# A change to a kernel

A Trainium2 kernel in raw Bass. Each change is traced through the code before it is run; then its result is given, and at the end why.

## The inputs

From the reference program:

~~~python
kernel_name = 'mk_gnn_preln_d2_gnn_r8_2edf58'
~~~

The reference program's inputs, by name, type and shape:

~~~text
x: float32 [12500, 32]
src: int32 [400000]
dst: int32 [400000]
edge_attr_3: float32 [400000, 3]
edge_weight: float32 [400000]
L0_gnn_Wq: float32 [32, 32]
L0_gnn_Wk: float32 [32, 32]
L0_gnn_Wv: float32 [32, 32]
L0_gnn_Wo: float32 [32, 32]
L1_gnn_w1: float32 [1, 64]
L1_gnn_b1: float32 [64]
L1_gnn_w2: float32 [64, 384]
L1_gnn_b2: float32 [384]
~~~

## The kernel

This version passes the check below. Parts that the changes do not touch are left out, as marked.

~~~python
from contextlib import ExitStack
from math import pi, sqrt
import concourse.bass as bass
from concourse import mybir
FP32 = mybir.dt.float32
BF16 = mybir.dt.bfloat16
FP16 = mybir.dt.float16
I32 = mybir.dt.int32
U32 = mybir.dt.uint32
ALU = mybir.AluOpType
ACT = mybir.ActivationFunctionType
AX = mybir.AxisListType
P = 128
NODES, EDGES, D = 12500, 400000, 32
HEADS, DH = 4, 8
BLOCKS = 98
NODES_PAD = P * BLOCKS
GROUP = 4
# ... lines 19 to 21 left out
T = 54
SLOTS = 3132
CHUNKS = SLOTS // T
PAIRS = CHUNKS // 2
EDGES_PAD = P * SLOTS
TRI = 3
SIX = 2 * TRI
PACKS = 3
PACK = T // PACKS
HALF = PACK // 2 * P
PIECE = T * P // 4
TOP = float(1 << 14)
# ... lines 34 to 45 stand in the diff
HC = DH + 1
SUMS = HEADS * HC
HID = 64
VU = 8
JC = 16
COLS = 32
FOLDS = (3, 2, 3) * PACKS
# ... lines 53 to 62 left out
def spread_front(ap, n):
    return ap.rearrange("p (o a) -> p o a", o=1).to_broadcast([ap.shape[0], n, ap.shape[1]])
def chain(engine, done, base=0):
    count = [0]
    def settle():
        engine.wait_ge(done, base + count[0])
    def step(instruction, hold=True):
        count[0] += 1
        instruction.then_inc(done, 1)
        if hold:
            settle()
    step.count, step.settle = count, settle
    return step
def own_block(engine):
    engine.addr_align(alignment=256, offset=0, max_nops=0)
# ... lines 78 to 90 left out
def build_identity(pool, step, ident):
    step(pool.memset(ident[:, :], 0.0))
    step(pool.affine_select(out=ident[:, :], in_=ident[:, :], compare_op=ALU.not_equal, fill=1.0,
                            base=0, pattern=[[-1, P]], channel_multiplier=1))
# ... lines 95 to 104 left out
    step(nc.vector.scalar_tensor_tensor(out=h, in0=h, scalar=0.0, in1=spread(var[:, :], D),
                                        op0=ALU.max, op1=ALU.mult))
def prologue(nc, a, k):
    with ExitStack() as ctx:
        sb = lambda name, shape, dt=FP32: ctx.enter_context(nc.sbuf_tensor(name, shape, dt))
        pb = lambda name, shape, dt=FP32: ctx.enter_context(nc.psum_tensor(name, shape, dt))
        sem = lambda name: ctx.enter_context(nc.semaphore(name))
# ... lines 112 to 114 left out
        zeros = sb("zeros", [P, SLOTS])
# ... lines 116 to 147 left out
        q_filled = sem("q_filled")
        pool_done, vec_done, act_done = sem("pool_done"), sem("vec_done"), sem("act_done")
        consts_ready, root_asked, root_done = sem("consts_ready"), sem("root_asked"), sem("root_done")
        staged, turned, hT_ready, projected, q_out, kv_out = (sem(n) for n in (
            "staged", "turned", "hT_ready", "projected", "q_out", "kv_out"))
        onehots, counted, rows_asked, ends_loaded = (sem(n) for n in ("onehots", "counted", "rows_asked", "ends_loaded"))
        rows_here = [sem(f"rows_here{i}") for i in range(PARTS)]
        first_asked, q_spread, tables, ptr_out, table_asked = (sem(n) for n in (
            "first_asked", "q_spread", "tables", "ptr_out", "table_asked"))
        own_here, qfirst_here, lns = sem("own_here"), sem("qfirst_here"), sem("lns")
        hT_free = sem("hT_free")
        with nc.Block(no_gpsimd_drain=True) as block:
            @block.sync
            def _(sp):
# ... lines 162 to 166 left out
                        sp.dma_start(wqkv[j * D:(j + 1) * D, j, n * D:(n + 1) * D], a[w]).then_inc(w_loaded, 16)
                dst = a["dst"].rearrange("(p s) -> p s", s=SLOTS)
                with nc.allow_non_contiguous_dma(reason="one word per partition"):
# ... lines 170 to 175 stand in the diff
                sp.dma_start(a["q"].rearrange("(p b) c -> p b c", b=BLOCKS), q[:, 0:BLOCKS, :]).then_inc(tables, 16)
                sp.wait_ge(table_asked, 1)
                sp.dma_start(a["ptr"].rearrange("(p b) c -> p b c", b=BLOCKS), pair[:, :, :]).then_inc(ptr_out, 16)
# ... lines 179 to 181 left out
            def _(pool):
                step = chain(pool, pool_done)
                nc.gpsimd.iota(starts_i[:, :], pattern=[[BLOCKS, P + 1]], base=0, channel_multiplier=0).then_inc(consts_ready, 1)
                nc.gpsimd.iota(lows_i[:, :], pattern=[[1, BB]], base=0, channel_multiplier=0).then_inc(consts_ready, 1)
                nc.gpsimd.iota(nid_i[:, :], pattern=[[1, BB]], base=0, channel_multiplier=BLOCKS).then_inc(consts_ready, 1)
                nc.gpsimd.iota(edge_i[:, :], pattern=[[0, 1]], base=0, channel_multiplier=SLOTS).then_inc(consts_ready, 1)
# ... lines 188 to 197 left out
                pool.wait_ge(q_filled, 16 * D)
                pool.wait_ge(q_out, TURNS)
                for b in range(BLOCKS):
                    if b == BLOCKS - 10:
# ... lines 202 to 205 left out
                        nc.gpsimd.indirect_dma_start(own[:, :], None, a["ptr"], mine_at).then_inc(own_here, 16)
                        nc.gpsimd.indirect_dma_start(k["q_first"][:, :], None, a["q"], mine_at).then_inc(qfirst_here, 16)
                    if (b + 1) % PART == 0 or b == 0:
                        pool.wait_ge(first_asked, (b + 1) // PART + 1)
                    nc.gpsimd.indirect_dma_start(
                        a["qexp"], bass.IndirectOffsetOnAxis(ap=first_i[:, b:b + 1].bitcast(U32), axis=0),
                        q[:, b, :], None, bounds_check=EDGES_PAD - 1, oob_is_err=False).then_inc(q_spread, 16)
                pool.wait_ge(q_spread, 16 * BLOCKS)
                pool.wait_ge(qfirst_here, 16)
            @block.scalar
            def _(act):
# ... lines 217 to 223 stand in the diff
                with act.Fori(0, TURNS) as i:
                    act.wait_ge(turned, i + 1)
                    nc.scalar.activation(hT[:, :, :].rearrange("p g n -> p (g n)"),
                                         psT[:, :, :].rearrange("p a n -> p (a n)")[:, 0:BATCH * P],
                                         ACT.Copy).then_inc(hT_ready, 1)
                    act.wait_ge(projected, i + 1)
                    nc.scalar.activation(
                        q[:, bass.ds(i * (BATCH * GROUP), BATCH * GROUP), :].rearrange("p (g j) c -> p g j c", j=GROUP),
                        psM[:, :, 0:GROUP * 3 * D].rearrange("p g (j c) -> p g j c", j=GROUP)[:, :, :, 0:D],
                        ACT.Copy, scale=1.0 / sqrt(DH)).then_inc(q_out, 1)
            @block.tensor
            def _(pe):
                pe.wait_ge(onehots, 1)
                for s in range(SC_):
                    nc.tensor.matmul(psC[:, 0:BB], above[:, s, 0:P], ones[:, :], start=(s == 0), stop=False)
                    last = nc.tensor.matmul(psC[:, 0:BB], here[:, s, :], less[:, s, :], start=False, stop=(s == SC_ - 1))
                last.then_inc(counted, 1)
                pe.wait_ge(w_loaded, 16 * GROUP * 3)
                pe.wait_ge(pool_done, 4)
                with pe.Fori(0, TURNS) as i:
                    pe.wait_ge(staged, i + 1)
                    for g in range(BATCH):
                        last = nc.tensor.transpose(psT[:, (g * P) // 512, (g * P) % 512:(g * P) % 512 + P],
# ... lines 247 to 249 left out
                    for g in range(BATCH):
                        last = nc.tensor.matmul(psM[:, g, 0:GROUP * 3 * D], hT[:, g, :],
# ... lines 252 to 254 left out
            def _(vec):
# ... lines 256 to 288 left out
                for g in range(PARTS):
# ... lines 290 to 295 left out
                    lo, hi, at = ptr[:, part_lo:part_hi], ptr[:, part_lo + 1:part_hi + 1], slice(part_lo, part_hi)
# ... lines 297 to 301 left out
                lo, hi = ptr[:, 0:BLOCKS], ptr[:, 1:BB]
# ... lines 303 to 322 left out
def attention(nc, a, k):
    with ExitStack() as ctx:
        sb = lambda name, shape, dt=FP32: ctx.enter_context(nc.sbuf_tensor(name, shape, dt))
        sem = lambda name: ctx.enter_context(nc.semaphore(name))
        T1 = T + 1
        src_i = [sb(f"src_i{b}", [P, T], I32) for b in range(2)]
# ... lines 329 to 332 left out
        same = sb("same", [P, T1])
# ... lines 334 to 336 left out
        psQ, psD = (ctx.enter_context(nc.psum_tensor(n, [P, 2048], FP32)) for n in ("psQ", "psD"))
# ... lines 338 to 348 left out
        frame = [sb(f"frame_out{b}", [P, T, 9]) for b in range(2)]
        sgn, inv, xy = sb("sgn", [P, T]), sb("inv", [P, T]), sb("xy", [P, T])
        zrow = sb("zrow", [2, STATE])
        w1, b1, scale = sb("w1", [P, 1]), sb("b1", [P, 1]), sb("scale", [P, 1])
# ... lines 353 to 357 left out
        src_loaded, dst_loaded, attr_loaded, q_loaded, kv_here, stored = (
            [sem(f"{n}{b}") for b in range(2)] for n in ("src_loaded", "dst_loaded", "attr_loaded", "q_loaded", "kv_here", "stored"))
        kv_free, dst_free, attr_free, q_free = (sem(n) for n in ("kv_free", "dst_free", "attr_free", "q_free"))
        flags_ready, spread_ready, q_scanned, exps_asked, exps_ready = (sem(n) for n in (
            "flags_ready", "spread_ready", "q_scanned", "exps_asked", "exps_ready"))
        sums_ready, sums_copied, rn_asked, rn_ready = (sem(n) for n in ("sums_ready", "sums_copied", "rn_asked", "rn_ready"))
        frame_ready, frame_free = sem("frame_ready"), sem("frame_free")
# ... lines 365 to 368 left out
        vec_done, zrow_set, chunk_begun = sem("vec_done2"), sem("zrow_set"), sem("chunk_begun")
        edges = lambda name: a[name].rearrange("(p s) -> p s", s=SLOTS)
        with nc.Block(no_gpsimd_drain=True) as block:
            @block.sync
            def _(sp):
                base = a["dst_ext"]
                before = base[0:EDGES_PAD].rearrange("(p s) -> p s", s=SLOTS)
# ... lines 376 to 436 left out
            def _(pe):
                pe.wait_ge(scale_steps, 1)
                for j in range(3):
                    turn = nc.tensor.matmul(psD[0:1, j * P:(j + 1) * P], tops[:, j:j + 1], k["ident"][:, :], start=True, stop=True)
# ... lines 441 to 487 left out
            def _(vec):
# ... lines 489 to 522 left out
                with vec.Fori(0, PAIRS) as i:
                    step = chain(vec, vec_done, base + i * (2 * steps))
                    for b in range(2):
# ... lines 526 to 536 left out
                        step(v.tensor_copy(k["same"][:, bass.ds(i * 2 + b, 1), :].rearrange("p c t -> p (c t)"), same[:, :]))
# ... lines 538 to 561 left out
                        flat = lambda x: x[:, :, :].rearrange("p c t -> p (c t)")
# ... lines 563 to 589 left out
def node_attention(nc, a, k):
    with ExitStack() as ctx:
        sb = lambda name, shape, dt=FP32: ctx.enter_context(nc.sbuf_tensor(name, shape, dt))
        pb = lambda name, shape, dt=FP32: ctx.enter_context(nc.psum_tensor(name, shape, dt))
        sem = lambda name: ctx.enter_context(nc.semaphore(name))
        per_turn = BATCH * GROUP
        blocks_of = lambda i: min(per_turn, BLOCKS - i * per_turn)
        tail = sb("tail", [P, 3, SUMS])
        rows = sb("rows", [SUMS, 3, P])
# ... lines 599 to 615 left out
        wo_loaded, tail_ready, turned, rows_ready, ex_asked, ex_done, carry_ready, carry_back = (sem(n) for n in (
# ... lines 617 to 621 left out
        vec_done, pool_done = sem("vec_done3"), sem("pool_done3")
        with nc.Block(no_gpsimd_drain=True) as block:
# ... lines 624 to 663 left out
            def _(pe):
                pe.wait_ge(tail_ready, 1)
                for n in range(3):
                    last = nc.tensor.transpose(psA[0:SUMS, n, :], tail[:, n, :], ident[:, :])
# ... lines 668 to 672 left out
                for i in range(TURNS):
                    pe.wait_ge(staged, i + 1)
                    for g in range(BATCH):
                        last = nc.tensor.transpose(psT[:, g // 4, (g % 4) * P:(g % 4 + 1) * P], stage[:, g, :], ident[:, :])
                    last.then_inc(stage_turned, 1)
                    pe.wait_ge(hT_ready, i + 1)
                    for g in range(BATCH):
                        last = nc.tensor.matmul(psM[:, g // 4, (g % 4) * P:(g % 4 + 1) * P], hT[:, g, :],
# ... lines 681 to 683 left out
            def _(vec):
# ... lines 685 to 720 left out
                for i in range(TURNS):
# ... lines 722 to 737 left out
                    step(v.tensor_copy(turned_hs[:, at, 0:VU], hs[:, at, 0:VU]))
                    step(v.tensor_copy(turned_hs[:, at, VU:D].rearrange("p b (i u) -> p b u i", i=3),
                                       hs[:, at, VU:D].rearrange("p b (u i) -> p b u i", i=3)))
                    vec.sem_inc(h_ready, 1)
def tensor_product(nc, a, k):
    with ExitStack() as ctx:
# ... lines 744 to 750 stand in the diff
        whigh, wlow = sb("whigh", [P, 384], FP16), sb("wlow", [P, 384], FP16)
# ... lines 752 to 777 stand in the diff
            "radial_ready", "prod_done", "prod_ready", "sum_ready", "sum_free"))
        ops_copied, turned_ready, turned_copied, ops_free, flags_ready, red_free, scanned, run_copied = (sem(n) for n in (
            "ops_copied", "turned_ready", "turned_copied", "ops_free", "flags_ready4", "red_free", "scanned", "run_copied"))
        seeded, vec_done, chunk_begun = sem("seeded"), sem("vec_done4"), sem("chunk_begun4")
        with nc.Block(no_gpsimd_drain=True) as block:
            @block.sync
            def _(sp):
                sources = a["src"].rearrange("(p s) -> p s", s=SLOTS)
                frames = a["frame"].rearrange("(p s) c -> p (s c)", s=SLOTS)
                def load_src(b, at):
                    sp.dma_start(src_i[b][:, :], sources[:, bass.ds(at, T)]).then_inc(src_loaded[b], 16)
                def load_frame(b, at):
                    sp.dma_start(frame[b][:, :, :].rearrange("p t c -> p (t c)"), frames[:, bass.ds(at * 9, 9 * T)]).then_inc(frame_here[b], 16)
                def stack_up(r, pack, chunk, h, first=False):
                    if not first:
                        sp.wait_ge(radial_ready, (pack - 1) * GPP)
                    cols = slice(h * 2 * HALF, (h + 1) * 2 * HALF)
                    sp.dma_start(stack[:, r, :], a["hid"][bass.ds(chunk * P, P), cols]).then_inc(stacked[r], 16)
                    sp.dma_start(capped[0:HID, r, :], a["hid"][bass.ds(chunk * P, HID), cols]).then_inc(stacked[r], 16)
# ... lines 797 to 800 left out
                sp.dma_start(raw[0:HID, 1, :], a["w2"]).then_inc(w_loaded, 16)
                sp.dma_start(raw[HID:P, 1, :], a["b2"].to_broadcast([HID, 384])).then_inc(w_loaded, 16)
# ... lines 803 to 806 left out
                def body(i, last):
                    for b in range(2):
                        c1 = i * 2 + b + 1
                        if not (last and b == 1):
                            for h in range(PACKS):
                                pack = (b + 1) * PACKS + h
                                stack_up(pack % 2, i * (2 * PACKS) + pack, i * 2 + (b + 1), h)
                        if not last:
                            sp.wait_ge(frame_free, c1)
# ... lines 816 to 818 left out
            def _(pool):
                own_block(pool)
# ... lines 821 to 832 stand in the diff
                    pack, slot = g // GPP, g // GPP % 2
                    if g % GPP == 0:
                        pe.wait_ge(stacked[slot], (i + pack // 2) * 32 + 32)
                    pe.wait_ge(prod_done, 3 * (i * (2 * GPP) + g) + 3)
                    for t in range(TRI):
                        at = ((g % GPP) * TRI + t) * P
                        nc.tensor.matmul(psR[:, g % 2, t, 0:384], stack[:, slot, at:at + P], whigh[:, :], start=True, stop=False)
                        last_mm = nc.tensor.matmul(psR[:, g % 2, t, 0:384], capped[:, slot, at:at + P], wlow[:, :], start=False, stop=True)
                    last_mm.then_inc(radial_ready, 1)
                def sums(i, s):
                    r, q = s % 2, i * (2 * SPP) + s
                    pe.wait_ge(sum_free, q + 2)
                    pe.wait_ge(prod_done, q * 6 + 12)
# ... lines 846 to 851 left out
                    last_mm.then_inc(sum_ready, 1)
                pe.wait_ge(scales_steps, 1)
                nc.tensor.matmul(psS[0:1, 0:P], tops[:, :], ident[:, :], start=True, stop=True).then_inc(scales_back, 1)
                pe.wait_ge(scales_steps, 2)
                nc.tensor.matmul(psS[:, 0:3], ones_row[:, :], scales0[:, 1:4], start=True, stop=True).then_inc(scales_back, 1)
# ... lines 857 to 868 left out
            @block.scalar
            def _(act):
# ... lines 871 to 947 stand in the diff
                step(v.memset(zrow[:, :], 0.0))
# ... lines 949 to 955 stand in the diff
                    block_of = lambda lo, n: raw[:, x, lo:lo + n].rearrange("p (u v) -> p u v", u=VU)
                    r11 = raw[:, x, 192:384].rearrange("p (u v f) -> p u v f", u=VU, f=3)
                    to = new[:, x, 0:256].rearrange("p (j u) -> p u j", j=JC)
                    to_xy = new[:, x, 256:384].rearrange("p (j u) -> p u j", j=JC)
                    along, across = to[:, VU:2 * VU, VU:JC], to_xy[:, :, VU:JC]
                    for out_, frm, coef in (
                            (to[:, 0:VU, 0:VU], block_of(0, 64), N0 * C0),
# ... lines 963 to 990 left out
                step(v.tensor_tensor(wlow[0:HID, :], new[0:HID, 0, :], whigh[0:HID, :], ALU.subtract))
                bias, piece = new[HID:P, 1, :], new[HID:P, 0, :]
                step(v.tensor_scalar(bias, bias, scales[HID:P, 3:4], None, ALU.mult))
                step(v.memset(piece, 0.0))
                for j in range(3):
                    step(v.tensor_copy(wlow[HID:P, :], bias))
                    step(v.scalar_tensor_tensor(out=piece, in0=wlow[HID:P, :], scalar=ident[HID:P, HID + j:HID + j + 1], in1=piece, op0=ALU.mult, op1=ALU.add))
# ... lines 998 to 1097 stand in the diff
        pb = lambda name, shape, dt=FP32: ctx.enter_context(nc.psum_tensor(name, shape, dt))
        sem = lambda name: ctx.enter_context(nc.semaphore(name))
        per_turn = BATCH * GROUP
        blocks_of = lambda i: min(per_turn, BLOCKS - i * per_turn)
        tail, rows = sb("tail5", [P, 2, D]), sb("rows5", [D, 2, P])
# ... lines 1103 to 1106 left out
        tail_ready, turned, carry_ready, carry_back, patch_here, patch_ready, patched, x_ready, x_stored, vec_done = (
            sem(n) for n in ("tail_ready5", "turned5", "carry_ready5", "carry_back5", "patch_here5", "patch_ready5",
                             "patched5", "x_ready", "x_stored", "vec_done5"))
        sums_here = [sem(f"sums_here{i}") for i in range(TURNS)]
        with nc.Block(no_gpsimd_drain=True) as block:
# ... lines 1112 to 1120 left out
            def _(pool):
                nc.gpsimd.indirect_dma_start(patch[:, :], None, a["state2"], bass.IndirectOffsetOnAxis(
                    ap=k["end_i"][:, :].bitcast(U32), axis=0)).then_inc(patch_here, 16)
                pool.wait_ge(patch_ready, 1)
                nc.gpsimd.indirect_dma_start(a["state2"], bass.IndirectOffsetOnAxis(
                    ap=k["patch_i"][:, :].bitcast(U32), axis=0), patch[:, :], None,
                    bounds_check=EDGES_PAD - 1, oob_is_err=False).then_inc(patched, 16)
                pool.wait_ge(patched, 16)
                for b in range(BLOCKS):
                    nc.gpsimd.indirect_dma_start(state[:, b, :], None, a["state2"], bass.IndirectOffsetOnAxis(
                        ap=k["last_i"][:, b:b + 1].bitcast(U32), axis=0)).then_inc(sums_here[b // per_turn], 16)
            @block.tensor
            def _(pe):
                pe.wait_ge(tail_ready, 1)
                nc.tensor.transpose(psA[0:D, 0, :], tail[:, 0, :], k["ident"][:, :])
                nc.tensor.transpose(psA[0:D, 1, :], tail[:, 1, :], k["ident"][:, :]).then_inc(turned, 1)
                pe.wait_ge(carry_ready, 1)
                nc.tensor.transpose(psB[:, :], totals[:, 0:P], k["ident"][0:D, 0:D]).then_inc(carry_back, 1)
            @block.vector
# ... lines 1140 to 1146 stand in the diff
                step(v.tensor_copy(rows[:, :, :], psA[0:D, :, :]))
                step(v.memset(totals[:, 0:1], 0.0))
                step(v.tensor_tensor_scan(totals[:, 1:P + 1], rows[:, 1, :], rows[:, 0, :], 0.0, ALU.mult, ALU.add))
# ... lines 1150 to 1163 left out
def gnn_kernel(nc, a):
    with ExitStack() as ctx:
        sb = lambda name, shape, dt=FP32: ctx.enter_context(nc.sbuf_tensor(name, shape, dt))
# ... lines 1167 to 1176 left out
        k["same"] = sb("same_all", [P, CHUNKS, T + 1])
        k["tops0"] = sb("tops0", [1, 8])
        with ExitStack() as states:
            k["peak"] = states.enter_context(nc.sbuf_tensor("peak", [P, HEADS, T + 1], FP32))
# ... lines 1181 to 1187 stand in the diff
           L1_gnn_w1, L1_gnn_b1, L1_gnn_w2, L1_gnn_b2):
    import numpy as np
    import concourse.bacc as bacc
    from concourse.bass_utils import run_bass_kernel_spmd
    def padded(array, rows, value=0):
        array = np.asarray(array)
        fill = np.full((rows - array.shape[0],) + array.shape[1:], value, array.dtype)
# ... lines 1195 to 1220 left out
~~~

## The check

Each version is built for the chip and then run in the instruction-level simulator with its race detector on. The run must end, and the outputs must be finite and agree with the reference within bounds. A version can fail by a data race, a semaphore race, a deadlock, NaN or inf, wrong values, a read of memory that it has not written, or a refusal by the build. The simulator fills memory that was never written with NaN and refuses most reads of bytes that still belong to an earlier tile.

## Change 1, to the kernel above

~~~diff
--- before.py
+++ after.py
@@ -34,12 +34,15 @@
 GPC = T // TRI
 GPP = GPC // PACKS
 TWO_PACKS = CHUNKS * PACKS // 2
+TURN = 2 * PACKS
+SCANS = 4
 SPC = T // SIX
 SPP = SPC // PACKS
 ROWW = 128
 SP_, SC_ = 116, 27
 BB = BLOCKS + 1
 PARTS = 9
+FILLS = 11
 PART = BB // PARTS
 STATE = 40
 WEIGHT_AT = 1792
@@ -170,6 +173,9 @@
                     sp.dma_start(mine_i[:, :], dst[:, 0:1]).then_inc(ends_loaded, 16)
                     sp.dma_start(last_dst[:, :], dst[:, SLOTS - 1:SLOTS]).then_inc(ends_loaded, 16)
                     sp.dma_start(prev_dst[:, :], a["dst_ext"][0:EDGES_PAD].rearrange("(p s) -> p s", s=SLOTS)[:, 0:1]).then_inc(ends_loaded, 16)
+                rows = a["qexp"][0:EDGES_PAD, :].rearrange("(p s) c -> p (s c)", s=SLOTS)
+                for j in range(FILLS, D):
+                    sp.dma_start(rows[:, j * SLOTS:(j + 1) * SLOTS], zeros[:, :]).then_inc(q_filled, 16)
                 sp.wait_ge(q_out, TURNS)
                 sp.wait_ge(kv_out, TURNS)
                 sp.dma_start(a["kv"].rearrange("(p b) c -> p b c", b=BLOCKS), kv[:, 0:BLOCKS, :]).then_inc(tables, 16)
@@ -217,7 +223,7 @@
                 step = chain(act, act_done)
                 act.wait_ge(pool_done, 1)
                 rows = a["qexp"][0:EDGES_PAD, :].rearrange("(p s) c -> p (s c)", s=SLOTS)
-                for j in range(D):
+                for j in range(FILLS):
                     act.dma_start(rows[:, j * SLOTS:(j + 1) * SLOTS], zeros[:, :]).then_inc(q_filled, 16)
                 act.wait_ge(root_asked, 1)
                 nc.scalar.activation(var[:, :], var[:, :], ACT.Sqrt).then_inc(root_done, 1)
@@ -744,7 +750,7 @@
         sb = lambda name, shape, dt=FP32: ctx.enter_context(nc.sbuf_tensor(name, shape, dt))
         pb = lambda name, shape, dt=FP32: ctx.enter_context(nc.psum_tensor(name, shape, dt))
         sem = lambda name: ctx.enter_context(nc.semaphore(name))
-        T1 = T + 1
+        P1 = PACK + 1
         GC = SIX * COLS
         stack = sb("stack", [P, 2, 2 * HALF], FP16)
         capped = sb("capped", [P, 2, 2 * HALF], FP16)
@@ -752,26 +758,26 @@
         tops, tops0, scales0, scales = sb("tops4", [P, 1]), k["tops0"], sb("scales0", [1, 4]), sb("scales", [P, 4])
         ones_row = sb("ones_row4", [1, P])
         src_i = [sb(f"src4_{b}", [P, T], I32) for b in range(2)]
-        feat = [sb(f"feat{b}", [P, T, D]) for b in range(2)]
+        feat = [sb(f"feat{h}", [P, PACK, D]) for h in range(PACKS)]
         frame = [sb(f"frame{b}", [P, T, 9]) for b in range(2)]
-        ops = [sb(f"ops{b}", [P, T, 3 * JC]) for b in range(2)]
-        parts = sb("parts", [P, T, 3, 3 * VU])
+        ops = [sb(f"ops{b}", [P, PACK, 3 * JC]) for b in range(2)]
+        parts, back = sb("parts", [P, PACK, 3, 3 * VU]), sb("back", [P, PACK, 3, 3 * VU])
         prod = [sb(f"prod{r}", [P, SIX, JC, COLS]) for r in range(2)]
-        red = [sb(f"red{b}", [P, T, COLS]) for b in range(2)]
-        seed, run = sb("seed", [P, D, T1]), k["run"]
-        out = sb("out4", [P, T, D])
-        raw, new = (out[:, :, :].rearrange("p t c -> p (t c)")[:, n * 768:(n + 1) * 768].rearrange("p (x c) -> p x c", x=2) for n in range(2))
+        red = [sb(f"red{b}", [P, PACK, COLS]) for b in range(2)]
+        seed, run = sb("seed", [P, D, P1]), k["run"]
+        out = sb("out4", [P, PACK, D])
+        raw, new = sb("raw4", [P, 2, 384]), sb("new4", [P, 2, 384])
         zrow = sb("zrow4", [1, D])
         ident = k["ident"]
         psR = pb("psR", [P, 2, TRI, 512])
         psS = pb("psS", [P, 512])
         psF = pb("psF", [P, 512])
-        same_c = psF[:, 0:VU * T1].rearrange("p (c t) -> p c t", t=T1)
-        axes = psF[:, 0:9 * T].rearrange("p (t n i) -> p t n i", n=3, i=3)
+        axes = [psF[:, b * 9 * PACK:(b + 1) * 9 * PACK] for b in range(2)]
+        same_c = psF[:, 18 * PACK:18 * PACK + VU * P1].rearrange("p (c t) -> p c t", t=P1)
         w_loaded, zrow_set, rows_set = sem("w_loaded4"), sem("zrow_set4"), sem("rows_set")
         scales_steps, scales_back = sem("scales_steps"), sem("scales_back")
-        src_loaded, feat_here, frame_here, stacked = ([sem(f"{n}{b}") for b in range(2)] for n in (
-            "src_loaded4", "feat_here", "frame_here", "stacked"))
+        src_loaded, frame_here, stacked = ([sem(f"{n}{b}") for b in range(2)] for n in ("src_loaded4", "frame_here", "stacked"))
+        feat_here = [sem(f"feat_here{h}") for h in range(PACKS)]
         feat_free, frame_free, stored = sem("feat_free"), sem("frame_free4"), sem("stored4")
         axes_ready, axes_read = sem("axes_ready"), sem("axes_read")
         radial_ready, prod_done, prod_ready, sum_ready, sum_free = (sem(n) for n in (
@@ -821,12 +827,12 @@
                 with pool.Fori(0, PAIRS) as i:
                     for b in range(2):
                         pool.wait_ge(src_loaded[b], i * 16 + 16)
-                        pool.wait_ge(feat_free, i * 2 + b + 1)
-                        pool.sem_inc(chunk_begun, 1)
-                        for t in range(T):
-                            nc.gpsimd.indirect_dma_start(
-                                feat[b][:, t, :], None, a["h2"],
-                                bass.IndirectOffsetOnAxis(ap=src_i[b][:, t:t + 1].bitcast(U32), axis=0)).then_inc(feat_here[b], 16)
+                        for h in range(PACKS):
+                            pool.wait_ge(feat_free, i * TURN + b * PACKS + h + 1)
+                            for t in range(PACK):
+                                nc.gpsimd.indirect_dma_start(
+                                    feat[h][:, t, :], None, a["h2"],
+                                    bass.IndirectOffsetOnAxis(ap=src_i[b][:, h * PACK + t:h * PACK + t + 1].bitcast(U32), axis=0)).then_inc(feat_here[h], 16)
             @block.tensor
             def _(pe):
                 def radial(i, g):
@@ -871,77 +877,77 @@
                 act.wait_ge(zrow_set, 1)
                 act.dma_start(a["state2"][EDGES_PAD:EDGES_PAD + 1, :], zrow[:, :]).then_inc(stored, 16)
                 sources = a["src"].rearrange("(p s) -> p s", s=SLOTS)
-                def show_axes(b, copies, last_use):
-                    act.wait_ge(axes_read, copies)
-                    nc.scalar.activation(psF[:, 0:9 * T], frame[b][:, :, :].rearrange("p t c -> p (t c)"), ACT.Copy).then_inc(axes_ready, 1)
-                    if last_use:
-                        act.wait_ge(axes_ready, copies + 1)
+                def show_axes(i, j, waits=True):
+                    if j % PACKS == 0:
+                        act.wait_ge(frame_here[j // PACKS % 2], i * 16 + j // TURN * 16 + 16)
+                    if waits:
+                        act.wait_ge(axes_read, i * TURN + j - 1)
+                    at = j % PACKS * PACK
+                    nc.scalar.activation(axes[j % 2], frame[j // PACKS % 2][:, at:at + PACK, :].rearrange("p t c -> p (t c)"), ACT.Copy).then_inc(axes_ready, 1)
+                    if j % PACKS == PACKS - 1:
+                        act.wait_ge(axes_ready, i * TURN + j + 1)
                         act.sem_inc(frame_free, 1)
-                def scalars(b, c):
-                    act.wait_ge(feat_here[b], (c - b) * (8 * T) + 16 * T)
-                    act.wait_ge(ops_free, c + 1)
-                    nc.scalar.activation(ops[b][:, :, 0:VU], feat[b][:, :, 0:VU], ACT.Copy).then_inc(ops_copied, 1)
-                def turned(b, c):
-                    act.wait_ge(turned_ready, c + 1)
-                    nc.scalar.activation(ops[b][:, :, JC:JC + VU], ops[b][:, :, 2 * JC + VU:3 * JC], ACT.Copy, scale=-1.0).then_inc(turned_copied, 1)
-                    nc.scalar.activation(ops[b][:, :, 2 * JC:2 * JC + VU], ops[b][:, :, JC + VU:2 * JC], ACT.Copy).then_inc(turned_copied, 1)
-                def seed_scalars(b, c):
-                    act.wait_ge(sum_free, c * SPC + SPC + 2)
-                    act.wait_ge(scanned, c * (D // VU) + 1)
-                    nc.scalar.activation(seed[:, 0:VU, 1:T1], red[b][:, :, 0:VU].rearrange("p t u -> p u t"), ACT.Copy).then_inc(seeded, 1)
-                def flags(c, reads):
-                    act.wait_ge(axes_read, reads)
-                    nc.scalar.activation(same_c, spread_front(k["same"][:, bass.ds(c, 1), :].rearrange("p c t -> p (c t)"), VU), ACT.Copy).then_inc(flags_ready, 1)
-                def store(c, at):
-                    act.wait_ge(scanned, c * (D // VU) + (D // VU) + 1)
-                    act.wait_ge(stored, c * 16 + 16)
-                    nc.scalar.activation(out[:, :, :], run[:, :, 1:T1].rearrange("p c t -> p t c"), ACT.Copy).then_inc(run_copied, 1)
-                    act.wait_ge(run_copied, c + 2)
-                    act.dma_start(a["state2"][0:EDGES_PAD, :].rearrange("(p s) c -> p (s c)", s=SLOTS)[:, bass.ds(at * D, T * D)],
+                def scalars(i, j):
+                    act.wait_ge(feat_here[j % PACKS], i * (2 * 16 * PACK) + (j // PACKS + 1) * (16 * PACK))
+                    act.wait_ge(ops_free, i * TURN + j + 1)
+                    nc.scalar.activation(ops[j % 2][:, :, 0:VU], feat[j % PACKS][:, :, 0:VU], ACT.Copy).then_inc(ops_copied, 1)
+                def turned(i, j):
+                    act.wait_ge(turned_ready, i * TURN + j + 1)
+                    o = ops[j % 2]
+                    nc.scalar.activation(o[:, :, JC:JC + VU], o[:, :, 2 * JC + VU:3 * JC], ACT.Copy, scale=-1.0).then_inc(turned_copied, 1)
+                    nc.scalar.activation(o[:, :, 2 * JC:2 * JC + VU], o[:, :, JC + VU:2 * JC], ACT.Copy).then_inc(turned_copied, 1)
+                def evict(i, j, s):
+                    if s == 0:
+                        act.wait_ge(red_free, i * TURN + j + 1)
+                    act.wait_ge(sum_ready, i * (TURN * SPP) + j * SPP + s + 1)
+                    nc.scalar.activation(red[j % 2][:, s * SIX:(s + 1) * SIX, :].rearrange("p t c -> p (t c)"),
+                                         psS[:, 0:GC], ACT.Copy, scale=scales[:, 2:3]).then_inc(sum_free, 1)
+                def seeds(i, j):
+                    act.wait_ge(sum_free, i * (TURN * SPP) + j * SPP + SPP + 2)
+                    act.wait_ge(scanned, i * (TURN * SCANS) + j * SCANS + 1)
+                    nc.scalar.activation(seed[:, 0:VU, 1:P1], red[j % 2][:, :, 0:VU].rearrange("p t u -> p u t"), ACT.Copy).then_inc(seeded, 1)
+                    at = j % PACKS * PACK + 1
+                    nc.scalar.activation(same_c[:, :, 1:P1], spread_front(
+                        k["same"][:, bass.ds(i * 2 + j // PACKS, 1), at:at + PACK].rearrange("p c t -> p (c t)"), VU), ACT.Copy).then_inc(flags_ready, 1)
+                def store(i, j):
+                    act.wait_ge(scanned, i * (TURN * SCANS) + j * SCANS + SCANS + 1)
+                    act.wait_ge(stored, i * (TURN * 16) + j * 16 + 16)
+                    nc.scalar.activation(out[:, :, :], run[:, :, 1:P1].rearrange("p c t -> p t c"), ACT.Copy).then_inc(run_copied, 1)
+                    act.wait_ge(run_copied, i * TURN + j + 2)
+                    act.dma_start(a["state2"][0:EDGES_PAD, :].rearrange("(p s) c -> p (s c)", s=SLOTS)[:, bass.ds(i * (TURN * PACK * D) + j * (PACK * D), PACK * D)],
                                   out[:, :, :].rearrange("p t c -> p (t c)")).then_inc(stored, 16)
                 act.wait_ge(rows_set, 1)
-                act.wait_ge(frame_here[0], 16)
-                nc.scalar.activation(psF[:, 0:9 * T], frame[0][:, :, :].rearrange("p t c -> p (t c)"), ACT.Copy).then_inc(axes_ready, 1)
+                show_axes(0, 0, waits=False)
                 scalars(0, 0)
                 turned(0, 0)
                 def body(i, first, last):
-                    for b in range(2):
-                        c = i * 2 + b
-                        at = i * (2 * T) + b * T
-                        more = not (last and b == 1)
-                        for s in range(SPC):
-                            if s == 0:
-                                act.wait_ge(red_free, c + 1)
-                            if s == 4 and not (first and b == 0):
-                                flags(c - 1, c * 2 + 1)
-                            if s == 5 and more:
-                                act.wait_ge(scanned, c * (D // VU) + 1)
-                                act.wait_ge(frame_here[1 - b], (c + b) * 8 + 16)
-                                show_axes(1 - b, c * 2 + 1, False)
-                            act.wait_ge(sum_ready, c * SPC + s + 1)
-                            nc.scalar.activation(red[b][:, s * SIX:(s + 1) * SIX, :].rearrange("p t c -> p (t c)"),
-                                                 psS[:, 0:GC], ACT.Copy, scale=scales[:, 2:3]).then_inc(sum_free, 1)
-                            if s == 0 and not last:
-                                act.dma_start(src_i[b][:, :], sources[:, bass.ds(at + 2 * T, T)]).then_inc(src_loaded[b], 16)
-                            if s == 0 and not (first and b == 0):
-                                show_axes(1 - b, c * 2, True)
-                                seed_scalars(1 - b, c - 1)
-                            if s == 5 and not (first and b == 0):
-                                store(c - 1, at - T)
-                            if s == 5 and more:
-                                scalars(1 - b, c + 1)
-                            if s == 7 and more:
-                                turned(1 - b, c + 1)
+                    for j in range(TURN):
+                        begun, more = not (first and j == 0), not (last and j == TURN - 1)
+                        if begun:
+                            evict(i, j - 1, SPP - 1)
+                            seeds(i, j - 1)
+                        if more:
+                            show_axes(i, j + 1, waits=begun)
+                        evict(i, j, 0)
+                        if more:
+                            scalars(i, j + 1)
+                        if begun:
+                            store(i, j - 1)
+                        evict(i, j, 1)
+                        if j % PACKS == PACKS - 1 and not last:
+                            b = j // PACKS
+                            act.dma_start(src_i[b][:, :], sources[:, bass.ds(i * (2 * T) + (b + 2) * T, T)]).then_inc(src_loaded[b], 16)
+                        if more:
+                            turned(i, j + 1)
                 pairs_apart(act, body)
-                show_axes(1, CHUNKS * 2 - 1, True)
-                seed_scalars(1, CHUNKS - 1)
-                flags(CHUNKS - 1, CHUNKS * 2)
-                store(CHUNKS - 1, SLOTS - T)
-                act.wait_ge(stored, 16 * (CHUNKS + 1))
+                evict(PAIRS - 1, TURN - 1, SPP - 1)
+                seeds(PAIRS - 1, TURN - 1)
+                store(PAIRS - 1, TURN - 1)
+                act.wait_ge(stored, 16 * (CHUNKS * PACKS + 1))
             @block.vector
             def _(vec):
                 v = nc.vector
-                for primed, n in ((feat_free, 2), (prod_done, 6), (sum_free, 2), (ops_free, 2),
+                for primed, n in ((feat_free, PACKS), (prod_done, 6), (sum_free, 2), (ops_free, 2),
                                   (red_free, 2), (scanned, 1), (run_copied, 1)):
                     vec.sem_inc(primed, n)
                 step = chain(vec, vec_done)
@@ -949,7 +955,8 @@
                 vec.sem_inc(zrow_set, 1)
                 step(v.memset(capped[HID:P, :, :], TOP))
                 step(v.memset(ones_row[:, :], 1.0))
-                step(v.memset(run[:, :, T:T1], 0.0))
+                step(v.memset(run[:, :, PACK:P1], 0.0))
+                step(v.memset(same_c, 0.0))
                 vec.sem_inc(rows_set, 1)
                 vec.wait_ge(w_loaded, 64)
                 for x in range(2):
@@ -998,100 +1005,101 @@
                     step(v.tensor_tensor(bias, bias, wlow[HID:P, :], ALU.subtract))
                 step(v.tensor_copy(wlow[HID:P, :], piece))
                 vec.sem_inc(scales_steps, 1)
-                def components(step, b, c, n, copies):
-                    def add_up(n):
-                        return v.tensor_reduce(ops[b][:, :, n * JC + VU:(n + 1) * JC], parts[:, :, n, :].rearrange("p t (i u) -> p t u i", i=3), axis=AX.X, op=ALU.add)
-                    if n < 3:
-                        if n == 0:
-                            vec.wait_ge(feat_here[b], (c - b) * (8 * T) + 16 * T)
-                            vec.wait_ge(axes_ready, copies)
+                def rotate(step, i, j):
+                    f = feat[j % PACKS]
+                    vec.wait_ge(feat_here[j % PACKS], i * (2 * 16 * PACK) + (j // PACKS + 1) * (16 * PACK))
+                    vec.wait_ge(axes_ready, i * TURN + j + 1)
+                    for n in range(3):
                         step(v.tensor_tensor(parts[:, :, n, :].rearrange("p t (i u) -> p t i u", i=3),
-                                             feat[b][:, :, VU:D].rearrange("p t (i u) -> p t i u", i=3),
-                                             axes[:, :, n, :].rearrange("p t (i o) -> p t i o", o=1).to_broadcast([P, T, 3, VU]), ALU.mult), hold=False)
-                        return
+                                             f[:, :, VU:D].rearrange("p t (i u) -> p t i u", i=3),
+                                             frame_of(j, n).rearrange("p t (i o) -> p t i o", o=1).to_broadcast([P, PACK, 3, VU]), ALU.mult), hold=False)
+                def operands(step, i, j):
                     step.settle()
-                    if n == 3:
-                        vec.sem_inc(axes_read, 1)
-                        vec.wait_ge(ops_copied, c + 1)
-                        vec.sem_inc(feat_free, 1)
-                        step(add_up(0), hold=False)
-                        step(add_up(1), hold=False)
-                    else:
-                        add_up(2).then_inc(turned_ready, 1)
-                def products(b, c, s):
-                    r, q = (b * SPC + s) % 2, c * SPC + s
+                    vec.wait_ge(ops_copied, i * TURN + j + 1)
+                    vec.sem_inc(feat_free, 1)
+                    add_up = lambda n: v.tensor_reduce(ops[j % 2][:, :, n * JC + VU:(n + 1) * JC], parts[:, :, n, :].rearrange("p t (i u) -> p t u i", i=3),
+                                                       axis=AX.X, op=ALU.add)
+                    step(add_up(0), hold=False)
+                    step(add_up(1), hold=False)
+                    add_up(2).then_inc(turned_ready, 1)
+                def frame_of(j, n):
+                    return axes[j % 2].rearrange("p (t n i) -> p t n i", n=3, i=3)[:, :, n, :]
+                def products(i, j, s):
+                    q = i * (TURN * SPP) + j * SPP + s
+                    r = (j * SPP + s) % 2
                     vec.wait_ge(sum_free, q + 1)
                     if s == 0:
-                        vec.wait_ge(turned_ready, c + 1)
+                        vec.wait_ge(turned_ready, i * TURN + j + 1)
                     for half in range(2):
                         g = 2 * s + half
                         ts = slice(g * TRI, (g + 1) * TRI)
-                        vec.wait_ge(radial_ready, c * GPC + g + 1)
+                        vec.wait_ge(radial_ready, i * (TURN * GPP) + j * GPP + g + 1)
                         to = prod[r][:, half * TRI:(half + 1) * TRI, :, :]
                         for lo, n, frm in ((0, 2 * VU, 0), (2 * VU, VU, 256), (3 * VU, VU, 256)):
                             x = max(0, lo // VU - 1)
                             if s == 0 and half == 0 and x == 1:
-                                vec.wait_ge(turned_copied, c * 2 + 2)
+                                vec.wait_ge(turned_copied, i * (TURN * 2) + j * 2 + 2)
                             v.tensor_tensor(to[:, :, :, lo:lo + n], psR[:, g % 2, :, frm:frm + n * JC].rearrange("p t (j u) -> p t j u", j=JC),
-                                            ops[b][:, ts, x * JC:(x + 1) * JC].rearrange("p t (j o) -> p t j o", o=1).to_broadcast([P, TRI, JC, n]),
+                                            ops[j % 2][:, ts, x * JC:(x + 1) * JC].rearrange("p t (j o) -> p t j o", o=1).to_broadcast([P, TRI, JC, n]),
                                             ALU.mult).then_inc(prod_done, 1)
-                def fold(b, c, s):
-                    r, q = (b * SPC + s) % 2, c * SPC + s
+                def fold(i, j, s):
+                    q = i * (TURN * SPP) + j * SPP + s
+                    r = (j * SPP + s) % 2
                     vec.wait_ge(prod_done, q * 6 + 12)
                     v.tensor_tensor(prod[r][:, :, 0:FOLDS[s], :], prod[r][:, :, 0:FOLDS[s], :], prod[r][:, :, JC // 2:JC // 2 + FOLDS[s], :], ALU.add).then_inc(prod_ready, 1)
-                def finish(step, b, c, n, copies):
-                    flat = lambda x, lo, hi: x[:, lo:hi, :].rearrange("p c t -> p (c t)")
-                    if n < 3:
-                        if n == 0:
-                            vec.wait_ge(sum_free, c * SPC + SPC + 2)
-                            vec.wait_ge(axes_ready, copies)
-                        step(v.tensor_tensor(parts[:, :, n, :].rearrange("p t (o u) -> p t o u", o=3),
-                                             red[b][:, :, (n + 1) * VU:(n + 2) * VU].rearrange("p t (o u) -> p t o u", o=1).to_broadcast([P, T, 3, VU]),
-                                             axes[:, :, n, :].rearrange("p t (i o) -> p t i o", o=1).to_broadcast([P, T, 3, VU]), ALU.mult), hold=False)
-                        return
+                def rotate_back(step, i, j):
+                    vec.wait_ge(sum_free, i * (TURN * SPP) + j * SPP + SPP + 2)
+                    for n in range(3):
+                        step(v.tensor_tensor(back[:, :, n, :].rearrange("p t (o u) -> p t o u", o=3),
+                                             red[j % 2][:, :, (n + 1) * VU:(n + 2) * VU].rearrange("p t (o u) -> p t o u", o=1).to_broadcast([P, PACK, 3, VU]),
+                                             frame_of(j, n).rearrange("p t (i o) -> p t i o", o=1).to_broadcast([P, PACK, 3, VU]), ALU.mult), hold=False)
+                def add_back(step, i, j):
                     step.settle()
-                    if n == 3:
-                        vec.sem_inc(axes_read, 1)
-                        vec.sem_inc(red_free, 1)
-                    elif n == 4:
-                        vec.wait_ge(scanned, c * (D // VU) + 1)
-                        step(v.tensor_copy(seed[:, :, 0], run[:, :, T]), hold=False)
-                        step(v.tensor_reduce(seed[:, VU:D, 1:T1].rearrange("p x t -> p t x"),
-                                             parts[:, :, :, :].rearrange("p t n x -> p t x n"), axis=AX.X, op=ALU.add), hold=False)
-                    else:
-                        if n == 5:
-                            vec.wait_ge(seeded, c + 1)
-                            vec.wait_ge(flags_ready, c + 1)
-                            vec.wait_ge(run_copied, c + 1)
-                        for kind in range((n - 5) * 2, (n - 5) * 2 + 2):
-                            lo = kind * VU
-                            v.tensor_tensor_scan(flat(run, lo, lo + VU), flat(same_c, 0, VU),
-                                                 flat(seed, lo, lo + VU), 0.0, ALU.mult, ALU.add).then_inc(scanned, 1)
-                for n in range(5):
-                    components(step, 0, 0, n, 1)
-                base, per_chunk = step.count[0], 10
-                of_finish = 5
-                before = {1: (0, 1), 2: (2,), 3: (3, 4), 4: (5, 6)}
-                ahead = {5: (0,), 6: (1, 2), 7: (3,), 8: (4,)}
+                    vec.sem_inc(axes_read, 1)
+                    vec.sem_inc(red_free, 1)
+                    vec.wait_ge(scanned, i * (TURN * SCANS) + j * SCANS + 1)
+                    step(v.tensor_copy(seed[:, :, 0], run[:, :, PACK]), hold=False)
+                    turn = lambda n: back[:, :, n, :].rearrange("p t x -> p x t")
+                    step(v.tensor_tensor(seed[:, VU:D, 1:P1], turn(0), turn(1), ALU.add))
+                    step(v.tensor_tensor(seed[:, VU:D, 1:P1], seed[:, VU:D, 1:P1], turn(2), ALU.add), hold=False)
+                def scan(step, i, j):
+                    flat = lambda x, lo: x[:, lo:lo + VU, :].rearrange("p c t -> p (c t)")
+                    step.settle()
+                    vec.wait_ge(seeded, i * TURN + j + 1)
+                    vec.wait_ge(flags_ready, i * TURN + j + 1)
+                    vec.wait_ge(run_copied, i * TURN + j + 1)
+                    for kind in range(SCANS):
+                        v.tensor_tensor_scan(flat(run, kind * VU), flat(same_c, 0), flat(seed, kind * VU), 0.0, ALU.mult, ALU.add).then_inc(scanned, 1)
+                rotate(step, 0, 0)
+                operands(step, 0, 0)
+                base, per_pack, of_finish = step.count[0], 11, 6
                 def body(i, first, last):
-                    step = chain(vec, vec_done, base + i * (2 * per_chunk) - (0 if first else of_finish))
-                    for b in range(2):
-                        c = i * 2 + b
-                        for s in range(SPC):
-                            products(b, c, s)
-                            if not (first and b == 0):
-                                for n in before.get(s, ()):
-                                    finish(step, 1 - b, c - 1, n, c * 2 + 1)
-                            if not (last and b == 1):
-                                for n in ahead.get(s, ()):
-                                    components(step, 1 - b, c + 1, n, c * 2 + 2)
-                            fold(b, c, s)
+                    step = chain(vec, vec_done, base + i * (TURN * per_pack) - (0 if first else of_finish))
+                    for j in range(TURN):
+                        begun, more = not (first and j == 0), not (last and j == TURN - 1)
+                        products(i, j, 0)
+                        fold(i, j, 0)
+                        products(i, j, 1)
+                        if begun:
+                            rotate_back(step, i, j - 1)
+                        fold(i, j, 1)
+                        if begun:
+                            add_back(step, i, j - 1)
+                        products(i, j, 2)
+                        if more:
+                            rotate(step, i, j + 1)
+                        fold(i, j, 2)
+                        if begun:
+                            scan(step, i, j - 1)
+                        if more:
+                            operands(step, i, j + 1)
                         vec.sem_inc(ops_free, 1)
                 pairs_apart(vec, body)
-                step = chain(vec, vec_done, base + (CHUNKS - 1) * per_chunk)
-                for n in range(7):
-                    finish(step, 1, CHUNKS - 1, n, CHUNKS * 2)
-                vec.wait_ge(run_copied, CHUNKS + 1)
+                step = chain(vec, vec_done, base + (CHUNKS * PACKS - 1) * per_pack)
+                rotate_back(step, PAIRS - 1, TURN - 1)
+                add_back(step, PAIRS - 1, TURN - 1)
+                scan(step, PAIRS - 1, TURN - 1)
+                vec.wait_ge(run_copied, CHUNKS * PACKS + 1)
 def node_sums(nc, a, k):
     with ExitStack() as ctx:
         sb = lambda name, shape, dt=FP32: ctx.enter_context(nc.sbuf_tensor(name, shape, dt))
@@ -1140,7 +1148,7 @@
             def _(vec):
                 v = nc.vector
                 step = chain(vec, vec_done)
-                step(v.tensor_copy(tail[:, 0, :], k["run"][:, :, T]))
+                step(v.tensor_copy(tail[:, 0, :], k["run"][:, :, PACK]))
                 step(v.tensor_copy(tail[:, 1, :], k["whole"][:, :].to_broadcast([P, D])))
                 vec.sem_inc(tail_ready, 1)
                 vec.wait_ge(turned, 1)
@@ -1181,7 +1189,7 @@
             k["sums"] = states.enter_context(nc.sbuf_tensor("sums", [P, SUMS, T + 1], FP32))
             attention(nc, a, k)
             node_attention(nc, a, k)
-        k["run"] = sb("run", [P, D, T + 1])
+        k["run"] = sb("run", [P, D, PACK + 1])
         tensor_product(nc, a, k)
         node_sums(nc, a, k)
 def kernel(x, src, dst, edge_attr_3, edge_weight, L0_gnn_Wq, L0_gnn_Wk, L0_gnn_Wv, L0_gnn_Wo,
~~~

### Trace

1. The hunks in order.
- Constants: `TURN = 6`, `SCANS = 4`, `FILLS = 11`.
- Prologue SP: new DMAs `zeros` → `qexp` rows j = 11..31, incrementing `q_filled`.
- Prologue ACT: the fill loop is cut to j = 0..10.
- `tensor_product` buffers: `feat` (now three), `ops`, `parts`, `red`, `seed` and `out` are sized by `PACK = 18`. `back`, `raw4` and `new4` are new. `axes[0..1]` and `same_c` are laid side by side in `psF`. `feat_here` has three semaphores.
- Pool: gathers go per pack, and `pool.sem_inc(chunk_begun, 1)` is removed.
- ACT: rewritten per pack j, using `axes_read`, `axes_ready`, `frame_free`, `src_loaded`, `stored`, `sum_free`.
- Vector: `feat_free` primed to 3, a new `memset(same_c)`, and per-pack `rotate`, `operands`, `rotate_back`, `add_back`, `scan`.
- `node_sums` and `gnn_kernel`: `run` has width `PACK + 1` and is read at column `PACK`.

2. Is the SP read of `zeros` ordered after its write? ACT guards its own fills with `act.wait_ge(pool_done, 1)`, which marks Pool's first chained step as the writer of `zeros` (that line, in 188 to 197, is left out). The new SP loop sits after the three `ends_loaded` DMAs and before `sp.wait_ge(q_out, TURNS)`. No wait on `pool_done` is added. The printed SP lines before the loop are the `wqkv` loads and the `dst` loads, which read DRAM and wait on nothing. Lines 162 to 166 are left out. As printed, 21 DMAs read `zeros[:, :]` with no edge from Pool's write, while Pool first runs four `iota` instructions. This is an unordered read and write of SBUF, and SP can read before the write lands. The count holds: 11 + 21 = 32 DMAs give 512 = `16 * D` for `pool.wait_ge(q_filled, 16 * D)`.

3. Numbers: `GPC = 18`, `GPP = 6`, `SPC = 9`, `SPP = 3`, `CHUNKS = 58`, `PAIRS = 29`, 174 packs.

4. `psF` is `[P, 512]` fp32, which is one 2 KiB bank. `axes[0]` takes columns 0..161, `axes[1]` 162..323, and `same_c` 324..475 (8 × 19 = 152), so all fit. The Trainium skill, "PSUM — Partial Sum Buffer", states that two engines on one bank and quadrant collide even on disjoint columns, reads included. Every ACT write to `psF` therefore has to be ordered against every vector access to it.
- The old code ordered them: `show_axes` and `flags` each waited on `axes_read`, and `show_axes` also followed a wait on `scanned`.
- First trip: `show_axes(0, 0, waits=False)` follows `act.wait_ge(rows_set, 1)`, which comes after the chained `memset(same_c)`. That pair is ordered.
- ACT then runs `scalars(0, 0)` and `turned(0, 0)`, which waits `turned_ready >= 1`. Vector gives this after `step.settle()` in `operands`, so `rotate(0, 0)` has finished reading. `show_axes(0, 1, waits=False)` is ordered after it, and the next vector read, `rotate(0, 1)`, waits `axes_ready >= 2`.

5. Trip j = 1 on ACT: `evict(0, 0, 2)`, then `seeds(0, 0)`, then `show_axes(0, 2)`.
- `seeds(0, 0)` waits `sum_free >= 5` and `scanned >= 1`, then writes `same_c[:, :, 1:P1]` in `psF`.
- On vector, `rotate_back(0, 0)` waits only `sum_free >= 0 + 0 + 3 + 2 = 5`, which `evict(0, 0, 2)` supplies. It then reads `frame_of(0, n)`, that is `axes[0]` in `psF`.
- The `same_c` write is issued after that increment and signals `flags_ready`. Vector waits on `flags_ready` only in `scan`, which is later.
- Does an indirect edge close it? `products(0, 1, 1)` waits `sum_free >= q + 1 = 5` (q = 4), the same value. `products(0, 1, 0)` waits `turned_copied >= 4`, from `turned(0, 1)`, which ACT issues before `evict(0, 0, 2)`. Neither wait reaches the `seeds` write.
- In the other direction, ACT does not wait on `axes_read` before `seeds`.
- So an ACT write to columns 324 and up and a vector read of columns 0..161 share one bank with no order. This repeats for every pack after the first.

6. `show_axes(0, 2)` waits `axes_read >= 1`, given in `add_back(0, 0)` after `step.settle()`, so reuse of `axes[0]` is ordered against `rotate_back(0, 0)`. The next vector access is `rotate(0, 2)`, behind `axes_ready >= 3`. For `seeds(0, 1)` against `scan(0, 0)`, the wait `scanned >= 5` is the primed 1 plus four scans, which closes that pair.

7. Is the reload of `src_i[b]` ordered after Pool's gathers? At j = 2, ACT has run `scalars(0, 2)` during j = 1, waiting `feat_here[2] >= 288 = 16 × 18`. Packs 0 and 1 were awaited the same way. All gathers from `src_i[0]` are complete before the DMA overwrites it. At j = 5, `scalars(i, 5)` waited `i × 576 + 576`, which is the full count for b = 1.

8. The removed `chunk_begun` increment: the semaphore is still declared. No printed line in `tensor_product` waits on it. The SP lines 816 to 818 are left out.

9. `feat_free`: Pool waits `i × 6 + b × 3 + h + 1`. With 3 primed, pack 3 needs 4, which `operands(0, 0)` gives after `settle` and `ops_copied >= 1`. `feat[0]` is free by then. A later fill cannot add to `feat_here[h]` early, because that wait holds it back.

10. Chain counts: each pack has `rotate` 3, `operands` 2, `rotate_back` 3 and `add_back` 3, which is 11 = `per_pack`, with `of_finish = 6`. The first body lacks 6 steps, so trip 1 starts at `base + 66 − 6`. The last body lacks 5, so the total before the tail is 174 × 11 − 11 = 173 × 11, matching `(CHUNKS * PACKS - 1) * per_pack`.

11. `stored`: the `zrow` DMA gives 16 and `store(0, 0)` waits 16. The end value is 16 × 175, matching the final wait. `frame_free` rises once per chunk (j = 2, 5), behind `axes_ready`. `show_axes(i, 6)` waits `frame_here[0] >= i × 16 + 32`, the next load of that slot.

12. Operands: each vector instruction takes at most one PSUM input, the PSUM writes are fp32, and column 0 of `same_c` is written by the new memset. With that flag at 0, `seed[:, :, 0]` copied from `run[:, :, PACK]` carries the running sum between packs. SBUF use shrinks.

13. Two unordered pairs stand on the printed lines. The first met is step 2, in the prologue: SP's DMAs read `zeros` with no wait on Pool's write. It could surface as a read of unwritten memory if SP gets there first, but it is a missing order on every schedule. The second is step 5, an unordered ACT write and vector read of the one `psF` bank from pack 1 onward, which holds even if a hidden SP wait closes the first. The counts show no deadlock. The forecast is a data race.

Verdict before the run: it fails with a data race (chance of passing: 7 in 100).

### Result

The version failed with a data race.

~~~text
PsumBankConflict: PSUM bank conflict (core 0): DVE READ(psF) and the earlier Activation WRITE(psF) both use PSUM bank 7, partitions 0-31, and nothing orders them: the earlier instruction is Activation instruction #863 and engine DVE is only synchronized with Activation instructions through #861.
Prior Instruction I-4073 : ACT Activation out=[dt.float32@psF_set+325:[[512, 128], [19, 8], [1, 18]]] in=[dt.float32@same_all_set+1:[[3190, 128], [0, 8], [1, 18]], 0, 1, 0] func=ActivationFunctionType.Copy  update:S[flags_ready4]++1
Current Instruction I-4870 : DVE TensorTensor wait:S[sum_free]>=5 out=[dt.float32@back_set:[[1296, 128], [72, 18], [1, 24]]] in=[dt.float32@red0_set+8:[[576, 128], [32, 18], [0, 3], [1, 8]], dt.float32@psF_set:[[512, 128], [9, 18], [1, 3], [0, 8]]] op=AluOpType.mult  update:S[vec_done4]++1
~~~

## Trying a fix

Step 5 found this: Activation #863 writes `same_c` (`psF_set+325`) while the DVE TensorTensor, waiting only `sum_free>=5`, reads `axes[0]` in bank 7. The flag write in `seeds` must wait for `axes_read`; `show_axes` next waits the same count, and its `axes_ready` covers the flags for `rotate`.

~~~diff
--- before.py
+++ after.py
@@ -907,4 +907,5 @@
                     act.wait_ge(scanned, i * (TURN * SCANS) + j * SCANS + 1)
                     nc.scalar.activation(seed[:, 0:VU, 1:P1], red[j % 2][:, :, 0:VU].rearrange("p t u -> p u t"), ACT.Copy).then_inc(seeded, 1)
+                    act.wait_ge(axes_read, i * TURN + j + 1)
                     at = j % PACKS * PACK + 1
                     nc.scalar.activation(same_c[:, :, 1:P1], spread_front(
~~~

The count `i * TURN + j + 1` is reached in `add_back(i, j)`, after `rotate_back` settles. Later vector accesses to `psF` follow `axes_ready` or `flags_ready`, so both directions close. No deadlock is expected: `add_back` raises `axes_read` using nothing that ACT issues after its last `evict` of that pack, and the tail agrees. The prologue ran without a report on `zeros`, so a hidden SP wait is likely. Left-out lines, such as a use of `chunk_begun`, remain the risk. Chance of passing: 85 in 100.

The patched version passed the check.

The run confirms that the pair is ordered and that the kernel ends with right values; it was not run on a chip. The patch cures the fault. It gives up the overlap of the flag copy with `rotate_back`, which one bank forbids. After the first pack, the `axes_read` wait in `show_axes` repeats the count that `seeds` has just met. That a hidden SP wait orders `zeros` was a guess at left-out lines.

## Why change 1 failed

The rule comes from the Trainium skill, "PSUM — Partial Sum Buffer": two engines must not use one bank and quadrant together, even on disjoint columns. On a chip, by that page, an overlap of a write with a read raises `PSUM_COLLISION` and mostly gives the read wrong data (not run).

Before the change, `flags` waited on `axes_read`, raised once `finish` had settled its reads of `axes`. The change moved the flag copy into `seeds` without that wait.

The trace in hindsight. The trace led with a wrong cause. Step 13 is false in "The first met is step 2": the first fault reported is step 5's pair, which step 5 named exactly, `sum_free >= 5` included.

Step 2's "an unordered read and write of SBUF" rested on left-out SP and Pool lines. The failing run reached `tensor_product` without that report, and the patched version passes with the SP fill loop untouched, so a left-out wait likely orders it. Step 13's "Two unordered pairs" and "it is a missing order on every schedule" then fall with it.

Step 8 also stopped at left-out lines; the patched version ends without the `chunk_begun` increment, so nothing there hangs on it. The same run bears out step 13 on deadlock. Step 5's "repeats for every pack" follows from the code, but the failing run stopped at its first pair. The counts in steps 3, 4, 7 and 9 to 11 recount correctly.

To carry over. When a change packs several views into one PSUM bank or reschedules the engines that use them, list every TensorE, ACT and vector access to that bank, and check that each cross-engine pair that shares a 32-partition quadrant is ordered, directly or through other waits, by a semaphore raised after the earlier access, whatever columns they touch.
